# First layer norm moved to the ScalarE square root, with the opening order of ScalarE and VectorE and the queue of the small parameter loads rearranged

A Trainium2 kernel in raw Bass, reviewed for correctness before it was run.

## The reference

~~~python
import numpy as np
import jax
import jax.numpy as jnp
def _softmax(x, axis=-1):
    return jax.nn.softmax(x, axis=axis)
def _gelu(x):
    return jax.nn.gelu(x, approximate=True)
def _silu(x):
    return jax.nn.silu(x)
def _sigmoid(x):
    return jax.nn.sigmoid(x)
def _layernorm(x, axis=-1, eps=1e-05):
    m = jnp.mean(x, axis=axis, keepdims=True)
    v = jnp.var(x, axis=axis, keepdims=True)
    return (x - m) / jnp.sqrt(v + eps)
def _scatter_add(tgt, idx, src, axis=0):
    return tgt.at[idx].add(src)
def _segment_sum(src, seg, n):
    return jax.ops.segment_sum(src, seg, n)
kernel_name = 'mk_perceiver_d1_seqx_r2_88ca54'
def setup_inputs(seed: int=0):
    np.random.seed(seed)
    _w = jnp.asarray
    def _rec_inputs():
        import jax
        import jax.numpy as jnp
        _rk = jax.random.key(seed)
        x = -0.0003929 + 0.9999 * jax.random.normal(jax.random.fold_in(_rk, 1), (8, 64, 512), jnp.float32)
        _lenS = 64 - jax.random.randint(jax.random.fold_in(_rk, 7), (8,), 0, max(1, 64 // 4) + 1, jnp.int32)
        _lenS2 = 512 - jax.random.randint(jax.random.fold_in(_rk, 8), (8,), 0, max(1, 512 // 4) + 1, jnp.int32)
        _ctx_1024P = jax.random.normal(jax.random.fold_in(_rk, 11), (8, 16, 512), jnp.float32)
        _ctx_1024c = jax.random.dirichlet(jax.random.fold_in(_rk, 511), 0.3 * jnp.ones((16,), jnp.float32), (8, 512))
        _ctx_1024t = jnp.einsum('bsk,bkd->bsd', _ctx_1024c, _ctx_1024P)
        _ctx_1024t = _ctx_1024t * jax.lax.rsqrt(jnp.mean(jnp.square(_ctx_1024t)) + 1e-12) * 0.953939
        ctx_1024 = -1.39393e-06 + 0.999914 * (_ctx_1024t + 0.3 * jax.random.normal(jax.random.fold_in(_rk, 611), (8, 512, 512), jnp.float32))
        return (x, ctx_1024)
    x, ctx_1024 = _rec_inputs()
    def _L0_xattn_setup():
        import jax, jax.numpy as jnp
        import numpy as np
        B, C_LEN, Q_LEN, D = (8, 1024, 256, 512)
        key = jax.random.key(seed)
        ks = jax.random.split(key, 10)
        scale = 1.0 / np.sqrt(D)
        return {'c': jax.random.normal(ks[0], (B, C_LEN, D), dtype=jnp.float32), 'q': jax.random.normal(ks[1], (B, Q_LEN, D), dtype=jnp.float32), 'w_cq': jax.random.normal(ks[2], (D,), dtype=jnp.float32) * scale, 'b_cq': jax.random.normal(ks[3], (), dtype=jnp.float32) * scale, 'w_c': jax.random.normal(ks[4], (D,), dtype=jnp.float32) * scale, 'b_c': jax.random.normal(ks[5], (), dtype=jnp.float32) * scale, 'w_q': jax.random.normal(ks[6], (D,), dtype=jnp.float32) * scale, 'b_q': jax.random.normal(ks[7], (), dtype=jnp.float32) * scale, 'W_l': jax.random.normal(ks[8], (D, 4 * D), dtype=jnp.float32) * (1.0 / np.sqrt(4 * D)), 'b_l': jax.random.normal(ks[9], (D,), dtype=jnp.float32) * (1.0 / np.sqrt(4 * D))}
    _L0_xattn_all = _L0_xattn_setup()
    _L0_xattn_in = {k: v for k, v in _L0_xattn_all.items() if k in ('w_cq', 'b_cq', 'w_c', 'b_c', 'w_q', 'b_q', 'W_l', 'b_l')}
    del _L0_xattn_all
    def _L0_attn_setup():
        import jax, jax.numpy as jnp
        import numpy as np
        import math
        D_MODEL = 512
        NUM_HEADS = 16
        HEAD_DIM = D_MODEL // NUM_HEADS
        B, S = (2, 1024)
        def _causal_attn(q, k, v):
            scale = 1.0 / math.sqrt(q.shape[-1])
            scores = jnp.einsum('bthd,bshd->bhts', q, k) * scale
            t = q.shape[1]
            mask = jnp.tril(jnp.ones((t, t), dtype=bool))
            scores = jnp.where(mask, scores, -jnp.inf)
            attn = jax.nn.softmax(scores, axis=-1)
            return jnp.einsum('bhts,bshd->bthd', attn, v)
        key = jax.random.key(seed)
        ks = jax.random.split(key, 7)
        sc = 0.02
        return {'x': jax.random.normal(ks[0], (B, S, D_MODEL), dtype=jnp.float32), 'Wqkv_w': jax.random.normal(ks[1], (3 * D_MODEL, D_MODEL), dtype=jnp.float32) * sc, 'Wqkv_b': jnp.zeros((3 * D_MODEL,), dtype=jnp.float32), 'conv_w': jax.random.normal(ks[2], (D_MODEL, D_MODEL, 3), dtype=jnp.float32) * sc, 'conv_b': jnp.zeros((D_MODEL,), dtype=jnp.float32), 'out_w': jax.random.normal(ks[3], (D_MODEL, D_MODEL), dtype=jnp.float32) * sc, 'out_b': jnp.zeros((D_MODEL,), dtype=jnp.float32)}
    _L0_attn_all = _L0_attn_setup()
    _L0_attn_in = {k: v for k, v in _L0_attn_all.items() if k in ('Wqkv_w', 'Wqkv_b', 'conv_w', 'conv_b', 'out_w', 'out_b')}
    del _L0_attn_all
    def _L0_ffn_setup():
        import jax, jax.numpy as jnp
        import numpy as np
        B, S, D, E, F = (2, 512, 512, 14, 1024)
        key = jax.random.key(seed)
        k0, k1, k2, k3 = jax.random.split(key, 4)
        h = jax.random.normal(k0, (B, S, D), jnp.float32)
        gate_w = jax.random.normal(k1, (E, D), jnp.float32) * 0.02
        w1 = jax.random.normal(k2, (E, D, F), jnp.float32) * (1.0 / np.sqrt(D).astype(np.float32))
        b1 = jnp.zeros((E, F), jnp.float32)
        w2 = jax.random.normal(k3, (E, F, D), jnp.float32) * (1.0 / np.sqrt(F).astype(np.float32))
        b2 = jnp.zeros((E, D), jnp.float32)
        return {'h': h, 'gate_w': gate_w, 'w1': w1, 'b1': b1, 'w2': w2, 'b2': b2}
    _L0_ffn_all = _L0_ffn_setup()
    _L0_ffn_in = {k: v for k, v in _L0_ffn_all.items() if k in ('gate_w', 'w1', 'b1', 'w2', 'b2')}
    del _L0_ffn_all
    return {'x': x, 'ctx_1024': ctx_1024, 'L0_xattn_w_cq': _L0_xattn_in['w_cq'], 'L0_xattn_b_cq': _L0_xattn_in['b_cq'], 'L0_xattn_w_c': _L0_xattn_in['w_c'], 'L0_xattn_b_c': _L0_xattn_in['b_c'], 'L0_xattn_w_q': _L0_xattn_in['w_q'], 'L0_xattn_b_q': _L0_xattn_in['b_q'], 'L0_xattn_W_l': _L0_xattn_in['W_l'], 'L0_xattn_b_l': _L0_xattn_in['b_l'], 'L0_attn_Wqkv_w': _L0_attn_in['Wqkv_w'], 'L0_attn_Wqkv_b': _L0_attn_in['Wqkv_b'], 'L0_attn_conv_w': _L0_attn_in['conv_w'], 'L0_attn_conv_b': _L0_attn_in['conv_b'], 'L0_attn_out_w': _L0_attn_in['out_w'], 'L0_attn_out_b': _L0_attn_in['out_b'], 'L0_ffn_gate_w': _L0_ffn_in['gate_w'], 'L0_ffn_w1': _L0_ffn_in['w1'], 'L0_ffn_b1': _L0_ffn_in['b1'], 'L0_ffn_w2': _L0_ffn_in['w2'], 'L0_ffn_b2': _L0_ffn_in['b2']}
def reference(x, ctx_1024, L0_xattn_w_cq, L0_xattn_b_cq, L0_xattn_w_c, L0_xattn_b_c, L0_xattn_w_q, L0_xattn_b_q, L0_xattn_W_l, L0_xattn_b_l, L0_attn_Wqkv_w, L0_attn_Wqkv_b, L0_attn_conv_w, L0_attn_conv_b, L0_attn_out_w, L0_attn_out_b, L0_ffn_gate_w, L0_ffn_w1, L0_ffn_b1, L0_ffn_w2, L0_ffn_b2):
    import jax
    import jax.numpy as jnp
    def _L0_xattn_ref(c, q, w_cq, b_cq, w_c, b_c, w_q, b_q, W_l, b_l):
        import jax, jax.numpy as jnp
        import numpy as np
        B, C_LEN, Q_LEN, D = (8, 1024, 256, 512)
        cq = jnp.einsum('bcd,bqd,d->bcq', c, q, w_cq) + b_cq
        s = (c @ w_c + b_c)[:, :, None] + (q @ w_q + b_q)[:, None, :] + cq
        a = jax.nn.softmax(s, axis=2)
        c2q_att = jnp.einsum('bcq,bqd->bcd', a, q)
        b_att = jax.nn.softmax(jnp.max(s, axis=2), axis=1)
        q2c_att = jnp.einsum('bc,bcd->bd', b_att, c)[:, None, :]
        x = jnp.concatenate([c, c2q_att, c * c2q_att, c * q2c_att], axis=-1)
        z = x @ W_l.T + b_l
        return z
    def _L0_attn_ref(x, Wqkv_w, Wqkv_b, conv_w, conv_b, out_w, out_b):
        import jax, jax.numpy as jnp
        import numpy as np
        import math
        D_MODEL = 512
        NUM_HEADS = 16
        HEAD_DIM = D_MODEL // NUM_HEADS
        B, S = (2, 1024)
        def _causal_attn(q, k, v):
            scale = 1.0 / math.sqrt(q.shape[-1])
            scores = jnp.einsum('bthd,bshd->bhts', q, k) * scale
            t = q.shape[1]
            mask = jnp.tril(jnp.ones((t, t), dtype=bool))
            scores = jnp.where(mask, scores, -jnp.inf)
            attn = jax.nn.softmax(scores, axis=-1)
            return jnp.einsum('bhts,bshd->bthd', attn, v)
        b, s, d = x.shape
        qkv = x @ Wqkv_w.T + Wqkv_b
        qkv = qkv.reshape(b, s, 3, NUM_HEADS, HEAD_DIM)
        q, k, v = (qkv[:, :, 0], qkv[:, :, 1], qkv[:, :, 2])
        ctx = _causal_attn(q, k, v)
        ctx_c = ctx.reshape(b, s, d).transpose(0, 2, 1)
        conv_out = jax.lax.conv_general_dilated(ctx_c, conv_w, window_strides=(1,), padding=[(1, 1)], dimension_numbers=('NCH', 'OIH', 'NCH')) + conv_b[None, :, None]
        q2 = conv_out.transpose(0, 2, 1).reshape(b, s, NUM_HEADS, HEAD_DIM)
        ctx2 = _causal_attn(q2, k, v)
        out = ctx2.reshape(b, s, d) @ out_w.T + out_b
        return out
    def _L0_ffn_ref(h, gate_w, w1, b1, w2, b2):
        import jax, jax.numpy as jnp
        import numpy as np
        B, S, D, E, F = (2, 512, 512, 14, 1024)
        Bb, Ss, Dd = h.shape
        x = h.reshape(Bb * Ss, Dd)
        logits = x @ gate_w.T
        probs = jax.nn.softmax(logits, axis=-1)
        top2_p, top2_i = jax.lax.top_k(probs, 2)
        w = top2_p / jnp.maximum(top2_p.sum(-1, keepdims=True), 1e-10)
        hh = jnp.einsum('nd,edf->nef', x, w1) + b1
        hh = jax.nn.gelu(hh, approximate=False)
        all_out = jnp.einsum('nef,efd->ned', hh, w2) + b2
        n = jnp.arange(x.shape[0])
        out0 = all_out[n, top2_i[:, 0]]
        out1 = all_out[n, top2_i[:, 1]]
        moe_out = w[:, 0:1] * out0 + w[:, 1:2] * out1
        result = jnp.clip(x + moe_out, -100.0, 100.0).reshape(Bb, Ss, Dd)
        return result
    x = x + _L0_xattn_ref(_layernorm(x, axis=-1), ctx_1024, L0_xattn_w_cq, L0_xattn_b_cq, L0_xattn_w_c, L0_xattn_b_c, L0_xattn_w_q, L0_xattn_b_q, L0_xattn_W_l, L0_xattn_b_l)
    x = x + _L0_attn_ref(_layernorm(x, axis=-1), L0_attn_Wqkv_w, L0_attn_Wqkv_b, L0_attn_conv_w, L0_attn_conv_b, L0_attn_out_w, L0_attn_out_b)
    x = x + _L0_ffn_ref(_layernorm(x, axis=-1), L0_ffn_gate_w, L0_ffn_w1, L0_ffn_b1, L0_ffn_w2, L0_ffn_b2)
    return x
_drawn_inputs = setup_inputs
def setup_inputs(seed=0):
    import zlib
    import numpy as np
    out = dict(_drawn_inputs(seed))
    spreads = {'L0_attn_Wqkv_b': (0.0, 0.1),
     'L0_attn_conv_b': (0.0, 2.0),
     'L0_attn_out_b': (0.0, 0.1),
     'L0_ffn_b1': (0.0, 0.372),
     'L0_ffn_b2': (0.0, 0.1)}
    factors = {'L0_attn_conv_w': 6.044}
    for name, (base, spread) in spreads.items():
        noise = np.random.default_rng([zlib.crc32(name.encode()), seed]).standard_normal(out[name].shape)
        drawn = base * np.exp(spread * noise) if base else spread * noise
        out[name] = jnp.asarray(drawn.astype(out[name].dtype))
    for name, factor in factors.items():
        out[name] = (out[name] * factor).astype(out[name].dtype)
    return out
~~~

## The kernel before

This version passed the check below.

Parts that the change does not touch are left out, as marked.

~~~python
from contextlib import ExitStack
import concourse.bass as bass
from concourse import mybir
F32 = mybir.dt.float32
F32R = mybir.dt.float32r
I32 = mybir.dt.int32
U32 = mybir.dt.uint32
BF16 = mybir.dt.bfloat16
ALU = mybir.AluOpType
ACT = mybir.ActivationFunctionType
AX = mybir.AxisListType
P = 128
B, S = 8, 64
D = 512
Q = 512
KT = D // P
N = B * S
NT = N // P
H, DH = 16, 32
HR = P // DH
E, F = 14, 1024
FT = F // P
MAX_BLOCKS = E + (2 * N - 1) // P + 1
OVER = MAX_BLOCKS - E
MORE = N // P - 1
ROW_BLOCKS = E + E * MORE + 1
EPS = 1e-5
MASKED = -1e30
CLIP = 100.0
CONSTS = 9
ROWS3 = 64 + E
SCORE_PARAMS = 4
PARAMS = 8
Q2C = 300
SCALE = float(DH) ** -0.5
def perceiver_kernel(nc, t, out):
    ctx = ExitStack()
    with ctx:
        def sb(name, shape, dt=F32):
            return ctx.enter_context(nc.sbuf_tensor(name, shape, dt))
        def overlaid(name, rounded_name, shape):
            with nc.sbuf_tensor(name, shape, F32) as plain:
                pass
            return plain, sb(rounded_name, shape, F32R)
        def sem(name):
            return ctx.enter_context(nc.semaphore(name))
        rows_dram = nc.dram_tensor("rows_dram", [ROW_BLOCKS * P, D], F32).ap()
# ... lines 48 to 106 left out
        PAIR = KT * B // 2 * (S + 2)
# ... lines 108 to 110 left out
        CONV_ORDER = (2, 0, 1)
# ... lines 112 to 146 left out
        G = 3 * FT // 4
        CH = G // 2
# ... lines 149 to 172 left out
        banks = ctx.enter_context(nc.psum_tensor("banks", [P, 8, 512], F32))
        pb = [banks[:, i, :] for i in range(8)]
        Z = pb[0:4]
        SC, TR, CQ, MI = pb[4:8]
        FB, PT, TB, PS, PO = pb[0:2], pb[2:4], pb[4], banks[:, 5:7, :], pb[7]
        LG = pb[6][:, 0:E]
        CNT = pb[5]
        HALF = (pb[4][:, 0:D // 2], pb[5][:, 0:D // 2])
        HP, HT, XT, YP = (pb[0:2], pb[2:4]), pb[4:6], pb[6], pb[7]
        XF = pb[2:4]
# ... lines 183 to 235 left out
        def tile(n):
            return slice(n * P, (n + 1) * P)
        def turn_bank(l, n):
            return TB if l == 2 else Z[n] if l == 1 or n >= 2 else (TR, CQ)[n]
        def out_bank(w):
            return TB if w else PO
        BEFORE = [("qk", 0, f) for f in range(0, 2 * KT, 2)]
        FILLS = BEFORE + [("v", 0), ("qk", 1, 0), ("qk", 1, 2), ("qk", 1, 4), ("qk", 1, 6),
# ... lines 244 to 247 left out
        def conv_half(i):
            return CONV_ORDER[i // 2], slice(2 * (i % 2), 2 * (i % 2) + 2), slice(
                KT * CONV_ORDER[i // 2] + 2 * (i % 2), KT * CONV_ORDER[i // 2] + 2 * (i % 2) + 2)
        def pieces(part, n):
            return parts_ahead[:, n - 1] if part == 0 and n else parts[:, part]
        def source(part, n):
# ... lines 254 to 261 left out
        WL_ORDER = (0, 3, 1, 2)
# ... lines 263 to 270 left out
        def _(sp):
            def load_x(n):
                sp.dma_start(x_res[:, n, :], t["x"][tile(n), :]).then_inc(x_in[n], 16)
            def load_ctxT(n):
                if n:
# ... lines 276 to 370 left out
            for n in range(NT):
                if n < NT // 2:
                    sp.wait_ge(final_ready, n + 1)
                else:
                    sp.wait_ge(final_last, n + 1 - NT // 2)
                sp.dma_start(out[tile(n), :], got[:, n, 0, :]).then_inc(out_stored, 16)
            sp.wait_ge(out_stored, 16 * NT)
        @block.scalar
        def _(act):
            for i in range(2):
                act.dma_start(wl[:, wl_half(i), :], t["wlT"][2 * P * i:2 * P * (i + 1), :].rearrange(
                    "(k p) n -> p k n", p=P)).then_inc(wl_first_in[i], 16)
            for dst, src in ((wcq, "wcqT"), (wq, "wqT")):
                act.dma_start(dst[:, :], t[src]).then_inc(widths_in, 16)
            act.dma_start(wc[:, :], t["wcT"]).then_inc(score_params_in, 16)
            for i, name in enumerate(("b_cq", "b_c", "b_q")):
                act.dma_start(scal[:, i:i + 1], t[name].to_broadcast([P, 1])).then_inc(score_params_in, 16)
            def copy_cT(l, n):
                act.wait_ge(cT_psum, NT * l + n + 1)
                nc.scalar.activation((c_hi if l == 1 else cT)[:, :, tile(n)], turn_bank(l, n)[:, :].rearrange(
                    "p (k n) -> p k n", k=KT), ACT.Copy).then_inc(cT_ready, 1)
            def widen_first():
                act.wait_ge(widths_in, 32)
                act.wait_ge(cT_ready, 1)
                for k in range(KT):
                    nc.scalar.activation(cwT[:, k, tile(0)], cT[:, k, tile(0)], ACT.Identity, bias=wq[:, k:k + 1],
                                         scale=wcq[:, k:k + 1]).then_inc(cw_ready, 1)
            def high_wl(i):
                act.wait_ge(wl_in[WL_ORDER[i // 2]] if i > 1 else wl_first_in[i], 16)
                nc.scalar.activation(wl_hi[:, wl_half(i), :], wl[:, wl_half(i), :], ACT.Copy).then_inc(wl_high, 1)
            def high_part(part, n):
                if part == 0:
                    act.wait_ge(cT_ready, n + 1)
                elif part == 1:
                    act.wait_ge(c2qT_ready, n + 1)
                elif part == 2:
                    act.wait_ge(cc_ready, n + 1)
                    if n:
                        act.wait_ge(z_psum, n)
                else:
                    act.wait_ge(cqT_ready, n + 1)
                nc.scalar.activation(pieces(part, n)[:, 0], source(part, n), ACT.Copy).then_inc(part_high[part], 1)
            def exp_scores(n):
                act.wait_ge(nmax_ready, n + 1)
                if n:
                    act.wait_ge(aT_psum, n)
                nc.scalar.activation(att[:, :], SC[:, :], ACT.Exp, bias=nmax[:, n:n + 1],
                                     accum_out=asum[:, n:n + 1]).then_inc(exp_done, 1)
            def turn_weights(n):
# ... lines 420 to 422 left out
                nc.scalar.activation(attT[:, :, :], TR[:, :].rearrange("p (k n) -> p k n", k=KT),
                                     ACT.Copy).then_inc(aT_ready, 1)
            def exp_maxima(n):
                act.wait_ge(msub_ready, n + 1)
                nc.scalar.activation(mT[:, :, :], mT[:, :, :], ACT.Exp).then_inc(mexp_done, 1)
            def copy_c2qT(n):
                act.wait_ge(c2qT_psum, n + 1)
                nc.scalar.activation(c2qT, TR[:, :].rearrange("p (k n) -> p k n", k=KT),
                                     ACT.Copy).then_inc(c2qT_ready, 1)
            def high_qkv(i):
                if i == 0:
                    act.wait_ge(wqkv_in, 16)
                    act.wait_ge(first_psum, NT)
                elif i == 4:
                    act.wait_ge(z_psum, NT)
                nc.scalar.activation(sixth_hi(i), wqkv[:, :, sixth(i)], ACT.Copy).then_inc(qkv_high, 1)
            high_wl(0)
            copy_cT(0, 0)
            high_part(0, 0)
            high_wl(1)
            widen_first()
            copy_cT(0, 1)
            high_part(0, 1)
            exp_scores(0)
            for n in range(2, NT):
                copy_cT(0, n)
                high_part(0, n)
            turn_weights(0)
            exp_maxima(0)
            for i in range(2, 6):
                high_wl(i)
            copy_c2qT(0)
            high_part(1, 0)
            high_part(3, 0)
            high_wl(6)
            high_wl(7)
            exp_scores(1)
            for n in range(1, NT):
# ... lines 461 to 473 left out
                if n == NT - 2:
                    act.wait_ge(zero_made, 2)
                    act.dma_start(rows_dram.rearrange("(b p) d -> p b d", p=P),
                                  zero_rows.unsqueeze(1).to_broadcast([P, ROW_BLOCKS, D])).then_inc(rows_zeroed, 16)
            high_part(2, NT - 1)
            def take(g):
# ... lines 480 to 482 left out
                if what == "v":
                    nc.scalar.activation(vN[:, n, :], bank[:, :], ACT.Copy).then_inc(fill_taken, 1)
                    act.wait_ge(fill_taken, g + 1)
                    act.sem_inc(v_ready, 1)
                    return
                if what == "conv":
                    f = FILLS[g][2]
                    nc.scalar.activation(qT[:, f, 2 * P * n:2 * P * (n + 1)],
                                         bank[:, 0:2 * P], ACT.Identity,
                                         bias=conv_b[:, f:f + 1]).then_inc(fill_taken, 1)
                    return
                for i in range(2):
# ... lines 495 to 504 left out
            def copy_prT(m):
# ... lines 506 to 508 left out
                for i in range(2):
                    nc.scalar.activation(prT[:, m % 2, 4 * i:4 * i + 4, :],
                                         PT[i][:, :].rearrange("p (c n) -> p c n", n=P),
                                         ACT.Copy).then_inc(pT_ready, 1)
            def high_conv(i):
                if i == 0:
                    act.wait_ge(conv_in, 16)
                tap, ks, tiles = conv_half(i)
                nc.scalar.activation(conv_hi[tap][:, ks, :], conv[:, tiles, :], ACT.Copy).then_inc(conv_high, 1)
            def split_ahead(b, parts):
                for k in parts:
                    act.wait_ge(ahead_in[2 * b + k // 2], 16)
                    nc.scalar.activation(ahead_hi[b][k], ahead_raw[b][k], ACT.Copy).then_inc(hi_ready, 1)
            def split_hi(u, arrived, loaded, parts):
                act.wait_ge(arrived, loaded)
                for k in parts:
                    nc.scalar.activation(w1_hi[:, u, k * F:(k + 1) * F], w1[:, u, k * F:(k + 1) * F],
                                         ACT.Copy).then_inc(hi_ready, 1)
            def exp_logits(n):
                act.wait_ge(top_ready, n + 1)
# ... lines 529 to 556 left out
            take(piece("v", 3))
            exponentials(3)
            copy_prT(2)
            take(piece("conv", 0, 0))
            take(piece("conv", 0, 1))
            split_ahead(0, range(2))
            copy_prT(3)
            split_ahead(0, range(2, 3))
            take(piece("conv", 0, 2))
            take(piece("conv", 0, 3))
            split_ahead(0, range(3, KT))
            def root(n):
                act.wait_ge(var_ready, n)
                nc.scalar.activation(sd[:, n:n + 1], mv[:, n, 1:2], ACT.Sqrt, bias=eps[:, 0:1]) \
                    .then_inc(root_ready, 1)
            take(piece("conv", 1, 0))
            exponentials(4)
            take(piece("conv", 1, 1))
            take(piece("conv", 1, 2))
            exponentials(5)
            copy_prT(4)
            take(piece("conv", 1, 3))
            split_ahead(1, range(1))
            exponentials(6)
            copy_prT(5)
# ... lines 582 to 596 left out
            def gelu(b, u, loaded, first=False):
# ... lines 598 to 606 left out
                if not first:
                    act.wait_ge(gelu_half, b + 1)
                    nc.scalar.activation(h_hi[u], hT[:, u, 0:G, :], ACT.Copy).then_inc(h_high, 1)
            def high_w2(b, u, loaded):
                act.wait_ge(w2_in[u], loaded)
                for i in range(CH):
                    at = slice(2 * i * D, 2 * (i + 1) * D)
                    nc.scalar.activation(w2_hi[u][i], w2[:, u, at], ACT.Copy).then_inc(w2_high, 1)
            def store_first(b, u):
                act.wait_ge(y_taken, b + 2)
                act.dma_start(rows_dram[b * P:(b + 1) * P, :], ysb[:, u, :]).then_inc(y_free[u], 16)
            def store_y(b, u, turn=None):
                row = rows_of(act, b)
                if turn is not None:
                    act.wait_ge(y_psum, b + 3)
                    act.wait_ge(y_free[u], 16 * turn)
                    nc.scalar.activation(ysb[:, u, :], YP[:, :], ACT.Copy).then_inc(y_taken, 1)
                act.wait_ge(y_taken, b + 2)
                act.dma_start(rows_dram.rearrange("(b p) d -> b p d", p=P)[bass.ds(row, 1)]
# ... lines 626 to 652 left out
            last = act.value_load(pairs_i[0:1, 1:2], min_val=E // 2 - 1, max_val=MAX_BLOCKS // 2 - 1)
            gelu(2 * last + 1, 1, 16 * last + 16, True)
            act.wait_ge(y_free[1], 16 * last + 16)
            for c in range(2):
                act.wait_ge(half_psum, c + 1)
                nc.scalar.activation(ysb[:, 1, c * D // 2:(c + 1) * D // 2], HALF[c], ACT.Copy).then_inc(half_taken, 1)
                if c == 0:
                    act.wait_ge(lastT_psum, 2)
                    nc.scalar.activation(last_wT[:, 1], XT[:, :].rearrange("p (t n) -> p t n", t=NT),
                                         ACT.Copy).then_inc(half_taken, 1)
        @block.gpsimd
        def _(pool):
            nc.gpsimd.memset(ident[:, :], 0.0).then_inc(pool_step, 1)
            nc.gpsimd.memset(before[:, :], 1.0).then_inc(pool_step, 1)
            nc.gpsimd.memset(causal[:, :], 0.0).then_inc(pool_step, 1)
            pool.wait_ge(pool_step, 3)
            nc.gpsimd.affine_select(out=ident[:, :], in_=ident[:, :], pattern=[[-1, P]], compare_op=ALU.not_equal,
                                    fill=1.0, base=0, channel_multiplier=1).then_inc(consts, 1)
            pool.wait_ge(consts, 1)
            nc.gpsimd.affine_select(out=before[:, :], in_=before[:, :], pattern=[[1, P]], compare_op=ALU.is_gt,
                                    fill=0.0, base=0, channel_multiplier=-1).then_inc(consts, 1)
            for j in range(2):
                pool.wait_ge(consts, 2 + j)
                v = causal[S * j:S * (j + 1), :]
                nc.gpsimd.affine_select(out=v, in_=v, pattern=[[-1, S]], compare_op=ALU.is_ge, fill=MASKED,
                                        base=0, channel_multiplier=1).then_inc(consts, 1)
            pool.wait_ge(consts, 4)
            nc.gpsimd.memset(ones[:, :], 1.0).then_inc(consts, 1)
            nc.gpsimd.memset(ones_bf[:, :], 1.0).then_inc(consts, 1)
            nc.gpsimd.memset(batt[:, :, :], 0.0).then_inc(consts, 1)
            nc.gpsimd.iota(expert_row_i[:, :], pattern=[[1, E]], base=0, channel_multiplier=0).then_inc(consts, 1)
            pool.wait_ge(consts, CONSTS - 1)
            nc.gpsimd.iota(over_row_i[:, :], pattern=[[1, OVER]], base=1, channel_multiplier=0).then_inc(consts, 1)
            nc.gpsimd.memset(zero_rows, 0.0).then_inc(zero_made, 1)
            nc.gpsimd.memset(b2_r[:, :].bitcast(F32), 0.0).then_inc(zero_made, 1)
            pool.wait_ge(s_psum, 1)
            for dst, src in ((qkv_b, "qkv_bT"), (conv_b, "conv_bT")):
                pool.dma_start(dst[:, :], t[src]).then_inc(params_in, 16)
            pool.dma_start(bl_row[:, :], t["b_l"].to_broadcast([P, D])).then_inc(params_in, 16)
            pool.dma_start(ob_row[:, :], t["out_b"].to_broadcast([P, D])).then_inc(params_in, 16)
            pool.dma_start(gate[:, :, :], t["gateT"].rearrange("(k p) e -> p k e", p=P)).then_inc(params_in, 16)
            pool.wait_ge(zero_made, 2)
            for i in range(3):
                pool.dma_start(b2_sb[32 * i:32 * i + E, :], t["b2"]).then_inc(params_in, 16)
            for u in range(2):
                pool.dma_start(b1_sb[:, u, :], t["b1T"][u]).then_inc(b1_in[u], 16)
            def norm_probabilities(m):
                pool.wait_ge(hrec_ready, m + 1)
                nc.gpsimd.tensor_tensor(prb[:, m % 2], prb[:, m % 2],
                                        hrec[:, m % 2, :].unsqueeze(2).to_broadcast([P, H, S]),
                                        ALU.mult).then_inc(pr_ready, 1)
            for i in range(4, 6):
                pool.wait_ge(qkv_high, i + 1)
                nc.gpsimd.tensor_tensor(wqkv_lo[:, :, sixth(i)], wqkv[:, :, sixth(i)],
                                        sixth_hi(i).bitcast(F32), ALU.subtract).then_inc(pool_low, 1)
            pool.wait_ge(z_psum, NT)
            pool.wait_ge(rows_zeroed, 16)
# ... lines 710 to 723 left out
            for n in range(NT):
                pool.wait_ge(slots_ready, n + 1)
                for c in range(2):
                    pool.indirect_dma_start(rows_dram, bass.IndirectOffsetOnAxis(ap=slot_i[:, c, n:n + 1], axis=0),
                                            cn[:, n, :], None).then_inc(scattered, 16)
            for u in range(2):
                nc.gpsimd.memset(ysb[:, u, :], 0.0).then_inc(y_free[u], 16)
# ... lines 731 to 746 left out
            for n in range(NT // 2):
                pool.wait_ge(clipped, n + 1)
                nc.gpsimd.tensor_tensor(got[:, n, 0, :], got[:, n, 0, :], x_res[:, n, :], ALU.add) \
                    .then_inc(final_ready, 1)
        @block.vector
        def _(dve):
            step = [0]
            def link(ins):
                step[0] += 1
                ins.then_inc(dve_step, 1)
                dve.wait_ge(dve_step, step[0])
            def variance(n):
                link(nc.vector.bn_stats(st[:, n, :], x_res[:, n, :]))
                nc.vector.bn_aggr(mv[:, n, :], st[:, n, :]).then_inc(var_ready, 1)
            def norm_by_root(n):
                dve.wait_ge(root_ready, n)
                link(nc.vector.reciprocal(rstd[:, n:n + 1], sd[:, n:n + 1]))
                nc.vector.tensor_scalar(cn[:, n, :], x_res[:, n, :], mv[:, n, 0:1], rstd[:, n:n + 1],
                                        ALU.subtract, ALU.mult).then_inc(normed, 1)
            def norm(n):
                link(nc.vector.bn_stats(st[:, n, :], x_res[:, n, :]))
                var, r, h = mv[:, n, 1:2], rstd[:, n:n + 1], sd[:, n:n + 1]
                link(nc.vector.bn_aggr(mv[:, n, :], st[:, n, :]))
                link(nc.vector.tensor_scalar(var, var, EPS, None, ALU.add))
                link(nc.vector.tensor_scalar(r.bitcast(I32), var.bitcast(I32), -0.5, 1597463007.0, ALU.mult, ALU.add))
                scale = 1.0
                for _ in range(3):
                    link(nc.vector.tensor_scalar(h, r, r, var, ALU.mult, ALU.mult))
                    link(nc.vector.scalar_tensor_tensor(r, h, 3.0 * scale * scale, r, ALU.subtract, ALU.mult))
                    scale = -2.0 * scale ** 3
                link(nc.vector.tensor_scalar(r, r, 1.0 / scale, None, ALU.mult))
                nc.vector.tensor_scalar(cn[:, n, :], x_res[:, n, :], mv[:, n, 0:1], r,
                                        ALU.subtract, ALU.mult).then_inc(normed, 1)
            def norm_others():
                rest = slice(1, NT)
                var, r, h = mv[:, rest, 1], rstd[:, rest], sd[:, rest]
                for n in range(1, NT):
                    dve.wait_ge(x_in[n], 16)
                    link(nc.vector.bn_stats(st[:, n, :], x_res[:, n, :]))
                    link(nc.vector.bn_aggr(mv[:, n, :], st[:, n, :]))
                link(nc.vector.tensor_scalar(var, var, EPS, None, ALU.add))
                link(nc.vector.tensor_scalar(r.bitcast(I32), var.bitcast(I32), -0.5, 1597463007.0, ALU.mult, ALU.add))
                scale = 1.0
                for _ in range(3):
                    link(nc.vector.tensor_tensor(h, r, r, ALU.mult))
                    link(nc.vector.tensor_tensor(h, h, var, ALU.mult))
                    link(nc.vector.scalar_tensor_tensor(r, h, 3.0 * scale * scale, r, ALU.subtract, ALU.mult))
                    scale = -2.0 * scale ** 3
                link(nc.vector.tensor_scalar(r, r, 1.0 / scale, None, ALU.mult))
            def normalise(n):
                nc.vector.tensor_scalar(cn[:, n, :], x_res[:, n, :], mv[:, n, 0:1], rstd[:, n:n + 1],
                                        ALU.subtract, ALU.mult).then_inc(normed, 1)
            dve.wait_ge(x_in[0], 16)
            norm(0)
            def widen(n):
                dve.wait_ge(cT_ready, n + 1)
                for k in range(KT):
                    nc.vector.tensor_scalar(cwT[:, k, tile(n)], cT[:, k, tile(n)], wcq[:, k:k + 1], wq[:, k:k + 1],
                                            ALU.mult, ALU.add).then_inc(cw_ready, 1)
            def score_maxima(n):
                dve.wait_ge(s_psum, n + 1)
                nc.vector.tensor_reduce(nmax[:, n:n + 1], SC[:, :], AX.X, ALU.max, negate=True) \
                    .then_inc(nmax_ready, 1)
            def token_sums(n):
                dve.wait_ge(r_psum, n + 1)
                dve.wait_ge(nmax_ready, n + 1)
                link(nc.vector.scalar_tensor_tensor(msum[:, n:n + 1], nmax[:, n:n + 1], -1.0, MI[:, 0:1],
                                                    ALU.mult, ALU.add))
                nc.vector.tensor_scalar(msum[:, n:n + 1], msum[:, n:n + 1], bsum[:, 0:1], None, ALU.add) \
                    .then_inc(m_ready, 1)
            def token_maxima(n):
# ... lines 818 to 820 left out
                nc.vector.tensor_tensor(mT[:, :, :], mT[:, :, :], mmax[:, :].unsqueeze(2).to_broadcast([1, 2, S]),
                                        ALU.subtract).then_inc(msub_ready, 1)
            def token_shares(n):
                dve.wait_ge(exp_done, n + 1)
# ... lines 825 to 841 left out
            def low_part(part, n):
                dve.wait_ge(part_high[part], n + 1)
                nc.vector.tensor_tensor(pieces(part, n)[:, 1], source(part, n), pieces(part, n)[:, 0].bitcast(F32),
                                        ALU.subtract).then_inc(part_low[part], 1)
            def low_wl(i):
                dve.wait_ge(wl_high, i + 1)
                nc.vector.tensor_tensor(wl_lo[:, wl_half(i), :], wl[:, wl_half(i), :],
                                        wl_hi[:, wl_half(i), :].bitcast(F32), ALU.subtract).then_inc(wl_low, 1)
            def low_qkv(i):
                dve.wait_ge(qkv_high, i + 1)
                nc.vector.tensor_tensor(wqkv_lo[:, :, sixth(i)], wqkv[:, :, sixth(i)],
                                        sixth_hi(i).bitcast(F32), ALU.subtract).then_inc(qk_low, 1)
            def times_batch_sum(n):
                dve.wait_ge(q2c_psum, n + 1)
# ... lines 856 to 866 left out
            def add_z(n):
                dve.wait_ge(z_psum, n + 1)
                link(nc.vector.tensor_tensor(x_res[:, n, :], Z[n][:, :], x_res[:, n, :], ALU.add))
                norm(n)
            def low_c(n):
                dve.wait_ge(cT_ready, NT + n + 1)
                nc.vector.tensor_tensor(c_lo[:, :, tile(n)], turn_bank(1, n)[:, :].rearrange("p (k n) -> p k n", k=KT),
                                        c_hi[:, :, tile(n)].bitcast(F32), ALU.subtract).then_inc(c_low, 1)
            def add_bias(n):
                dve.wait_ge(normed, n + 1)
                link(nc.vector.tensor_tensor(x_res[:, n, :], x_res[:, n, :], bl_row[:, :], ALU.add))
            def split_b2():
                low, spare = b2_sb[32:32 + E, :], c_hi[32:32 + E, 0, :]
                link(nc.vector.tensor_copy(spare, low))
                link(nc.vector.tensor_tensor(b2_r[32:32 + E, :], low, spare.bitcast(F32), ALU.subtract))
                for at in (0, 64):
                    link(nc.vector.tensor_copy(b2_r[at:at + E, :], b2_sb[at:at + E, :]))
            low_wl(0)
            low_part(0, 0)
            low_wl(1)
            norm_others()
            for n in range(1, NT):
                normalise(n)
            score_maxima(0)
            low_part(0, 1)
            dve.wait_ge(score_params_in, 16 * SCORE_PARAMS)
            link(nc.vector.tensor_reduce(bsum[:, :], scal[:, :], AX.X, ALU.add))
            token_sums(0)
            low_part(0, 2)
            widen(1)
            token_maxima(0)
            low_part(0, 3)
            token_shares(0)
            norm_sums(0)
            put_shares(0)
            low_wl(2)
            low_wl(3)
            low_wl(4)
# ... lines 905 to 945 left out
            add_z(NT - 2)
            dve.wait_ge(consts, CONSTS)
            link(nc.vector.tensor_copy(ident_bf[:, :], ident[:, :]))
            link(nc.vector.tensor_copy(before_bf[:, :], before[:, :]))
            link(nc.vector.tensor_copy(causal_bf[:, :, :], causal[:, :].unsqueeze(1).to_broadcast([P, 8, S])))
            link(nc.vector.tensor_copy(expert_row[:, :], expert_row_i[:, :]))
            link(nc.vector.tensor_copy(over_row[:, :], over_row_i[:, :]))
            link(nc.vector.tensor_scalar(offset[:, :], expert_row[:, :], float(P), None, ALU.mult))
            link(nc.vector.tensor_scalar(beyond[:, :], expert_row[:, :], float(P * (MORE - 1)), float(P * (E - 1)),
                                         ALU.mult, ALU.add))
            link(nc.vector.tensor_scalar(level[:, :], over_row[:, 0:MORE], float(P), None, ALU.mult))
            link(nc.vector.memset(zero_bf[:, :], 0.0))
            link(nc.vector.memset(eps[:, :], EPS))
            low_c(NT - 2)
            add_z(NT - 1)
            low_c(NT - 1)
            def softmax(m):
                u = m % 2
                dve.wait_ge(sc_psum, m + 1)
                if m >= 2:
                    dve.wait_ge(pexp_done, m - 1)
                scores = PS.rearrange("p b (g k) -> p (b g) k", k=S)
                link(nc.vector.tensor_reduce(hmax[:, :], scores, AX.X, ALU.max))
                nc.vector.tensor_tensor(sco[:, u], scores, hmax[:, :].unsqueeze(2).to_broadcast([P, H, S]),
                                        ALU.subtract).then_inc(sub_ready, 1)
            def sums(m):
                dve.wait_ge(pexp_done, m + 1)
                if m >= 2:
                    dve.wait_ge(pr_ready, m - 1)
                link(nc.vector.tensor_reduce(hsum[:, m % 2, :], prb[:, m % 2], AX.X, ALU.add))
                nc.vector.reciprocal(hrec[:, m % 2, :], hsum[:, m % 2, :]).then_inc(hrec_ready, 1)
            def take_out(m):
                n = m % NT
                dve.wait_ge(o_psum, 2 * m + 2)
                for w in range(2):
# ... lines 981 to 984 left out
                    else:
                        dst = cT[:, w:KT:2, tile(n)].rearrange("p h (b s) -> p h b s", b=2)
                    nc.vector.tensor_tensor(dst, src, bias, ALU.add).then_inc(o_ready, 1)
                if m >= NT:
                    return
                for w in range(2):
                    dve.wait_ge(o_ready, 2 * m + w + 1)
                    for hp in range(2):
                        k, b = w + 2 * hp, 2 * (n % 2)
                        at = 2 * P * w + P * hp
                        nc.vector.scalar_tensor_tensor(
                            o_lo[n // 2][:, k, b:b + 2, 1:S + 1],
                            out_bank(w)[:, at:at + P].rearrange("p (b s) -> p b s", b=2),
                            qkv_b[:, 2 * KT + k:2 * KT + k + 1],
                            o_hi[:, k, 2 * n:2 * n + 2, 1:S + 1].bitcast(F32), ALU.add, ALU.subtract).then_inc(o_low, 1)
            def low_conv(i):
                dve.wait_ge(conv_high, i + 1)
                tap, ks, tiles = conv_half(i)
                nc.vector.tensor_tensor(conv_lo[:, tiles, :], conv[:, tiles, :], conv_hi[tap][:, ks, :].bitcast(F32),
                                        ALU.subtract).then_inc(conv_low, 1)
            def add_out_bias(n):
                dve.wait_ge(normed, 2 * NT)
# ... lines 1007 to 1024 left out
            def after_choice(n):
                nc.vector.tensor_scalar(lneg[:, n:n + 1], top[:, n, 0:1], -1.0, None, ALU.mult).then_inc(top_ready, 1)
                if n + 1 < NT:
                    dve.wait_ge(sel_ready, n + 1)
# ... lines 1029 to 1055 left out
            def place_rest():
# ... lines 1057 to 1067 left out
                link(nc.vector.tensor_reduce(slot_k[:, :, rest], slots_c, AX.X, ALU.add))
                nc.vector.tensor_copy(slot_i[:, :, rest], slot_k[:, :, rest]).then_inc(slots_ready, NT - 1)
            def list_blocks():
                upto = cnt[:, NT - 1, E:2 * E]
# ... lines 1072 to 1120 left out
            def split_lo(b, u, parts, done=0):
                for i, k in enumerate(parts):
                    dve.wait_ge(hi_ready, KT * b + done + i + 1)
                    part = slice(k * F, (k + 1) * F)
                    nc.vector.tensor_tensor(w1_lo[:, u, part], w1[:, u, part], w1_hi[:, u, part].bitcast(F32),
                                            ALU.subtract).then_inc(lo_ready, 1)
            def split_lo_ahead(b, parts):
                for k in parts:
                    dve.wait_ge(hi_ready, KT * b + k + 1)
                    nc.vector.tensor_tensor(ahead[b][k], ahead_raw[b][k], ahead_hi[b][k].bitcast(F32),
                                            ALU.subtract).then_inc(lo_ready, 1)
            def take_xT(b, u):
                dve.wait_ge(xT_psum, b + 1)
# ... lines 1134 to 1273 left out
            nc.vector.tensor_tensor(wselT[64:ROWS3, :, :], turned[64:ROWS3], wselT[64:ROWS3, :, :].bitcast(F32),
                                    ALU.subtract).then_inc(wselT_psum, 1)
            for count, n in ((h_low, 2), (w2_low, 2 * CH)):
                dve.sem_inc(count, n)
# ... lines 1278 to 1310 left out
            for n in range(NT):
                close(n)
                if n >= NT // 2:
                    y = got[:, n, 0, :]
                    dve.wait_ge(clipped, n + 1)
                    nc.vector.tensor_tensor(y, y, x_res[:, n, :], ALU.add).then_inc(final_last, 1)
        @block.tensor
        def _(pe):
            mm = nc.tensor.matmul
            def transposes(bank, src):
                for k in range(KT):
                    ins = nc.tensor.transpose(bank[:, tile(k)], src[:, tile(k)], ident[:, :])
                return ins
            def turn_normed(l, n):
                pe.wait_ge(normed, NT * l + n + 1)
                transposes(turn_bank(l, n), cn[:, n, :]).then_inc(cT_psum, 1)
            pe.wait_ge(consts, CONSTS)
            def scores(n):
# ... lines 1329 to 1337 left out
            def project(n, part, ks=range(KT)):
                pe.wait_ge(part_high[part], n + 1)
                high, low = pieces(part, n)[:, 0], pieces(part, n)[:, 1]
                for k in ks:
# ... lines 1342 to 1353 left out
            def row_terms(n):
                if n:
                    pe.wait_ge(q2c_taken, n)
                else:
                    pe.wait_ge(score_params_in, 16 * SCORE_PARAMS)
                for k in range(KT):
                    ins = mm(MI[:, 0:1], cT[:, k, tile(n)], wc[:, k:k + 1], start=(k == 0), stop=(k == KT - 1))
# ... lines 1361 to 1368 left out
            def attend(n):
# ... lines 1370 to 1373 left out
                else:
                    pe.wait_ge(cT_ready, 2)
                for k in range(KT):
                    for j in range(2):
# ... lines 1378 to 1451 left out
            def fill(*slot, parts=(0, 1)):
# ... lines 1453 to 1460 left out
                if what == "qk":
                    pe.wait_ge(cT_ready, NT + 2 * n + 2)
                    pe.wait_ge(qk_low, slot[2] // 2 + 1)
                    tokens = slice(2 * P * n, 2 * P * (n + 1))
# ... lines 1465 to 1520 left out
            def outputs(m):
                n, u = m % NT, m % 2
                pe.wait_ge(pT_ready, 2 * m + 2)
                if m >= 2 * NT - 2:
                    pe.wait_ge(cT_ready, 2 * NT + 1)
                if m:
                    pe.wait_ge(o_ready, 2 * m)
# ... lines 1528 to 1556 left out
            def turn_gate(n):
                pe.wait_ge(normed, 2 * NT + n + 1)
                if n:
                    pe.wait_ge(cT_ready, 2 * NT + n)
                pe.wait_ge(o_ready, 2 * (NT + min(2 * n + 2, NT)))
                transposes(TB, cn[:, n, :]).then_inc(cT_psum, 1)
            def gate_logits(n):
                pe.wait_ge(cT_ready, 2 * NT + n + 1)
                pe.wait_ge(sub_ready, 2 * NT)
                if n:
# ... lines 1567 to 1704 left out
            def turn_hidden(b):
# ... lines 1706 to 1710 left out
                ins.then_inc(hT_psum, 1)
            def output(b, u, loaded, between=None):
                pe.wait_ge(gelu_done, b + 1)
                pe.wait_ge(w2_in[u], loaded)
# ... lines 1715 to 1724 left out
                ins.then_inc(y_psum, 1)
            def split_output(onto, b, u, at, width, between=None):
                for f in range(G, FT):
                    mm(onto, hT[:, u, f, :], w2[:, u, f * D + at:f * D + at + width], start=(f == G), stop=False)
# ... lines 1729 to 1812 left out
_NAMES = ["x", "ctx", "ctxT", "wcqT", "wqT", "wcT", "b_cq", "b_c", "b_q", "wlT", "b_l", "wqkvT", "qkv_bT", "convT",
          "conv_bT", "woT", "out_b", "gateT", "w1", "b1T", "w2", "b2"]
def kernel(x, ctx_1024, L0_xattn_w_cq, L0_xattn_b_cq, L0_xattn_w_c, L0_xattn_b_c, L0_xattn_w_q, L0_xattn_b_q,
# ... lines 1816 to 1840 left out
    for name in _NAMES:
        a = np.ascontiguousarray(laid[name])
        arrays["in_" + name] = a
        t[name] = nc.dram_tensor("in_" + name, a.shape, mybir.dt.from_np(a.dtype), kind="ExternalInput").ap()
    out = nc.dram_tensor("out", [N, D], F32, kind="ExternalOutput").ap()
# ... lines 1846 to 1849 left out
~~~

## The change

The change shortens the start of the kernel. The first layer norm's inverse roots come from a ScalarE `Sqrt` with `eps` as bias and a VectorE reciprocal, in place of the chain of Newton steps. Two throwaway activations into `steps` bring the Sqrt and Exp tables in early. The small score-parameter loads move from the ScalarE queue to the GpSimd queue, and the first rounded operand of the projection is taken straight from the PSUM transpose, so that ScalarE and VectorE reach the first matmuls sooner.

~~~diff
--- before.py
+++ after.py
@@ -379,13 +379,8 @@
         def _(act):
             for i in range(2):
                 act.dma_start(wl[:, wl_half(i), :], t["wlT"][2 * P * i:2 * P * (i + 1), :].rearrange(
                     "(k p) n -> p k n", p=P)).then_inc(wl_first_in[i], 16)
-            for dst, src in ((wcq, "wcqT"), (wq, "wqT")):
-                act.dma_start(dst[:, :], t[src]).then_inc(widths_in, 16)
-            act.dma_start(wc[:, :], t["wcT"]).then_inc(score_params_in, 16)
-            for i, name in enumerate(("b_cq", "b_c", "b_q")):
-                act.dma_start(scal[:, i:i + 1], t[name].to_broadcast([P, 1])).then_inc(score_params_in, 16)
             def copy_cT(l, n):
                 act.wait_ge(cT_psum, NT * l + n + 1)
                 nc.scalar.activation((c_hi if l == 1 else cT)[:, :, tile(n)], turn_bank(l, n)[:, :].rearrange(
                     "p (k n) -> p k n", k=KT), ACT.Copy).then_inc(cT_ready, 1)
@@ -397,8 +392,21 @@
                                          scale=wcq[:, k:k + 1]).then_inc(cw_ready, 1)
             def high_wl(i):
                 act.wait_ge(wl_in[WL_ORDER[i // 2]] if i > 1 else wl_first_in[i], 16)
                 nc.scalar.activation(wl_hi[:, wl_half(i), :], wl[:, wl_half(i), :], ACT.Copy).then_inc(wl_high, 1)
+            def high_first():
+                act.wait_ge(cT_psum, 1)
+                nc.scalar.activation(pieces(0, 0)[:, 0], turn_bank(0, 0)[:, :].rearrange("p (k n) -> p k n", k=KT),
+                                     ACT.Copy).then_inc(part_high[0], 1)
+            def first_roots():
+                act.wait_ge(var_ready, 1)
+                nc.scalar.activation(steps[:, 0:1], eps[:, 0:1], ACT.Sqrt)
+                act.wait_ge(var_ready, 2)
+                nc.scalar.activation(sd[:, 0:1], mv[:, 0, 1:2], ACT.Sqrt, bias=eps[:, 0:1]).then_inc(root_ready, 1)
+            def other_roots():
+                act.wait_ge(var_ready, 3)
+                nc.scalar.activation(sd[:, 1:NT], mv[:, 1:NT, 1], ACT.Sqrt, bias=eps[:, 0:1]).then_inc(root_ready, 1)
+                nc.scalar.activation(steps[:, 1:2], eps[:, 0:1], ACT.Exp)
             def high_part(part, n):
                 if part == 0:
                     act.wait_ge(cT_ready, n + 1)
                 elif part == 1:
@@ -435,13 +443,15 @@
                     act.wait_ge(first_psum, NT)
                 elif i == 4:
                     act.wait_ge(z_psum, NT)
                 nc.scalar.activation(sixth_hi(i), wqkv[:, :, sixth(i)], ACT.Copy).then_inc(qkv_high, 1)
+            first_roots()
             high_wl(0)
+            high_wl(1)
+            high_first()
             copy_cT(0, 0)
-            high_part(0, 0)
-            high_wl(1)
             widen_first()
+            other_roots()
             copy_cT(0, 1)
             high_part(0, 1)
             exp_scores(0)
             for n in range(2, NT):
@@ -565,9 +575,9 @@
             take(piece("conv", 0, 2))
             take(piece("conv", 0, 3))
             split_ahead(0, range(3, KT))
             def root(n):
-                act.wait_ge(var_ready, n)
+                act.wait_ge(var_ready, 3 + n)
                 nc.scalar.activation(sd[:, n:n + 1], mv[:, n, 1:2], ACT.Sqrt, bias=eps[:, 0:1]) \
                     .then_inc(root_ready, 1)
             take(piece("conv", 1, 0))
             exponentials(4)
@@ -661,8 +671,10 @@
                     nc.scalar.activation(last_wT[:, 1], XT[:, :].rearrange("p (t n) -> p t n", t=NT),
                                          ACT.Copy).then_inc(half_taken, 1)
         @block.gpsimd
         def _(pool):
+            for dst, src in ((wcq, "wcqT"), (wq, "wqT")):
+                pool.dma_start(dst[:, :], t[src]).then_inc(widths_in, 16)
             nc.gpsimd.memset(ident[:, :], 0.0).then_inc(pool_step, 1)
             nc.gpsimd.memset(before[:, :], 1.0).then_inc(pool_step, 1)
             nc.gpsimd.memset(causal[:, :], 0.0).then_inc(pool_step, 1)
             pool.wait_ge(pool_step, 3)
@@ -682,8 +694,11 @@
             nc.gpsimd.memset(batt[:, :, :], 0.0).then_inc(consts, 1)
             nc.gpsimd.iota(expert_row_i[:, :], pattern=[[1, E]], base=0, channel_multiplier=0).then_inc(consts, 1)
             pool.wait_ge(consts, CONSTS - 1)
             nc.gpsimd.iota(over_row_i[:, :], pattern=[[1, OVER]], base=1, channel_multiplier=0).then_inc(consts, 1)
+            pool.dma_start(wc[:, :], t["wcT"]).then_inc(score_params_in, 16)
+            for i, name in enumerate(("b_cq", "b_c", "b_q")):
+                pool.dma_start(scal[:, i:i + 1], t[name].to_broadcast([P, 1])).then_inc(score_params_in, 16)
             nc.gpsimd.memset(zero_rows, 0.0).then_inc(zero_made, 1)
             nc.gpsimd.memset(b2_r[:, :].bitcast(F32), 0.0).then_inc(zero_made, 1)
             pool.wait_ge(s_psum, 1)
             for dst, src in ((qkv_b, "qkv_bT"), (conv_b, "conv_bT")):
@@ -758,9 +773,9 @@
             def variance(n):
                 link(nc.vector.bn_stats(st[:, n, :], x_res[:, n, :]))
                 nc.vector.bn_aggr(mv[:, n, :], st[:, n, :]).then_inc(var_ready, 1)
             def norm_by_root(n):
-                dve.wait_ge(root_ready, n)
+                dve.wait_ge(root_ready, 2 + n)
                 link(nc.vector.reciprocal(rstd[:, n:n + 1], sd[:, n:n + 1]))
                 nc.vector.tensor_scalar(cn[:, n, :], x_res[:, n, :], mv[:, n, 0:1], rstd[:, n:n + 1],
                                         ALU.subtract, ALU.mult).then_inc(normed, 1)
             def norm(n):
@@ -776,29 +791,28 @@
                     scale = -2.0 * scale ** 3
                 link(nc.vector.tensor_scalar(r, r, 1.0 / scale, None, ALU.mult))
                 nc.vector.tensor_scalar(cn[:, n, :], x_res[:, n, :], mv[:, n, 0:1], r,
                                         ALU.subtract, ALU.mult).then_inc(normed, 1)
-            def norm_others():
-                rest = slice(1, NT)
-                var, r, h = mv[:, rest, 1], rstd[:, rest], sd[:, rest]
+            def variance_first():
+                nc.vector.memset(eps[:, :], EPS).then_inc(var_ready, 1)
+                dve.wait_ge(x_in[0], 16)
+                link(nc.vector.bn_stats(st[:, 0, :], x_res[:, 0, :]))
+                nc.vector.bn_aggr(mv[:, 0, :], st[:, 0, :]).then_inc(var_ready, 1)
+            def variance_others():
                 for n in range(1, NT):
                     dve.wait_ge(x_in[n], 16)
                     link(nc.vector.bn_stats(st[:, n, :], x_res[:, n, :]))
-                    link(nc.vector.bn_aggr(mv[:, n, :], st[:, n, :]))
-                link(nc.vector.tensor_scalar(var, var, EPS, None, ALU.add))
-                link(nc.vector.tensor_scalar(r.bitcast(I32), var.bitcast(I32), -0.5, 1597463007.0, ALU.mult, ALU.add))
-                scale = 1.0
-                for _ in range(3):
-                    link(nc.vector.tensor_tensor(h, r, r, ALU.mult))
-                    link(nc.vector.tensor_tensor(h, h, var, ALU.mult))
-                    link(nc.vector.scalar_tensor_tensor(r, h, 3.0 * scale * scale, r, ALU.subtract, ALU.mult))
-                    scale = -2.0 * scale ** 3
-                link(nc.vector.tensor_scalar(r, r, 1.0 / scale, None, ALU.mult))
+                    ins = nc.vector.bn_aggr(mv[:, n, :], st[:, n, :])
+                    if n < NT - 1:
+                        link(ins)
+                ins.then_inc(var_ready, 1)
             def normalise(n):
                 nc.vector.tensor_scalar(cn[:, n, :], x_res[:, n, :], mv[:, n, 0:1], rstd[:, n:n + 1],
                                         ALU.subtract, ALU.mult).then_inc(normed, 1)
-            dve.wait_ge(x_in[0], 16)
-            norm(0)
+            variance_first()
+            dve.wait_ge(root_ready, 1)
+            link(nc.vector.reciprocal(rstd[:, 0:1], sd[:, 0:1]))
+            normalise(0)
             def widen(n):
                 dve.wait_ge(cT_ready, n + 1)
                 for k in range(KT):
                     nc.vector.tensor_scalar(cwT[:, k, tile(n)], cT[:, k, tile(n)], wcq[:, k:k + 1], wq[:, k:k + 1],
@@ -881,11 +895,14 @@
                 link(nc.vector.tensor_tensor(b2_r[32:32 + E, :], low, spare.bitcast(F32), ALU.subtract))
                 for at in (0, 64):
                     link(nc.vector.tensor_copy(b2_r[at:at + E, :], b2_sb[at:at + E, :]))
             low_wl(0)
+            low_wl(1)
+            dve.wait_ge(cT_ready, 1)
             low_part(0, 0)
-            low_wl(1)
-            norm_others()
+            variance_others()
+            dve.wait_ge(root_ready, 2)
+            link(nc.vector.reciprocal(rstd[:, 1:NT], sd[:, 1:NT]))
             for n in range(1, NT):
                 normalise(n)
             score_maxima(0)
             low_part(0, 1)
@@ -954,9 +971,8 @@
             link(nc.vector.tensor_scalar(beyond[:, :], expert_row[:, :], float(P * (MORE - 1)), float(P * (E - 1)),
                                          ALU.mult, ALU.add))
             link(nc.vector.tensor_scalar(level[:, :], over_row[:, 0:MORE], float(P), None, ALU.mult))
             link(nc.vector.memset(zero_bf[:, :], 0.0))
-            link(nc.vector.memset(eps[:, :], EPS))
             low_c(NT - 2)
             add_z(NT - 1)
             low_c(NT - 1)
             def softmax(m):
~~~

## The check

The check is the build for the chip, then a run in the instruction-level simulator with its race detector on. The run must end, and the outputs must be finite and agree with the reference within bounds. The ways it can end:

A. it passes
B. a data race: two accesses to the same memory (SBUF, PSUM or DRAM) that nothing orders, a PSUM bank conflict among them
C. a semaphore race: a wait that different increments can meet, or an increment or clear that is not ordered with a wait and can change what the wait sees
D. deadlock or hang: instructions wait on each other for ever, whether the build finds the cycle, the simulator stops, or the run times out
E. NaN or inf turns up in an output or on the way
F. wrong values: finite, but they differ from the reference by more than the check allows
G. a read of memory that was never written or still holds another tile's data, or an access out of bounds
H. the build refuses the kernel: no space, an operand or instruction that the hardware rules do not allow, or a check of the builder such as low-precision accumulation
I. the chip stops the program with an error

## The review, before the run

**Counts of `var_ready`.** VectorE raises it at the `eps` memset (1), the tile 0 `bn_aggr` (2) and the last `bn_aggr` of `variance_others` (3). ScalarE waits for 1, 2 and 3 in that order. The third norm's `variance(n)` then gives 4, 5, 6 for n = 1..3, and `root` now waits for `3 + n`. All increments come from one in-order engine.

**Counts of `root_ready`.** `first_roots` gives 1 and `other_roots` gives 2. VectorE waits for 1 and 2, and `norm_by_root` waits for `2 + n`, which `root(n)` supplies as 3, 4, 5. The offsets agree.

**`mv`, `sd`, `rstd`.** `normalise(0)` reads `mv[:, 0, 0:1]`, whose `bn_aggr` is not linked on VectorE. The path is `bn_aggr` → `var_ready` 2 → Sqrt → `root_ready` 1 → VectorE, so the read is ordered. For tiles 1 and 2 `link(ins)` orders it, and for tile 3 the path is `var_ready` 3 → `root_ready` 2. Each reciprocal is linked before `normalise`. `mv[:, 1:NT, 1]` and `sd[:, 1:NT]` are both [128, 3].

**`eps`.** It is written once, at the head of VectorE, and ScalarE waits for `var_ready` 1 before its first read. The later memset is removed, so no second write meets `root`.

**`high_first`.** It waits for `cT_psum` 1 and reads TR as [P, KT, P], the shape that `high_part` wrote. `part_high[0]` = 1 no longer implies that `cT` holds tile 0. The only visible direct dependent is `low_part(0, 0)`, and it gets `dve.wait_ge(cT_ready, 1)`. On TensorE, `row_terms(0)` reads `cT`. Its order should come from `cw_ready`, raised after `widen_first` waited for `cT_ready`, or from `part_low`. For tiles 1 to 3 `high_part` still waits for `cT_ready`.

**PSUM bank TR.** ScalarE reads it twice, in queue order. The next TensorE write there turns `att`, which needs `exp_scores(0)`, later on the same ScalarE queue. No bank conflict is seen.

**`wcq`, `wq`.** Two loads give 32, and `widen_first` waits for 32. VectorE's `widen(1)` has no `widths_in` wait. It waits for `cT_ready` 2, raised by `copy_cT(0, 1)` behind `widen_first`, so the loads are ordered.

**`score_params_in`.** Four loads give 64, as both waits require. GpSimd issues them before `pool.wait_ge(s_psum, 1)`, so the scores cannot wait for a load stuck behind them. The loads do not transpose, so the GpSimd queue may carry them.

**Deadlock.** ScalarE in `other_roots` needs `var_ready` 3. VectorE reaches it after `low_wl(0)`, `low_wl(1)` and `low_part(0, 0)`. These need `wl_high` 2, `part_high[0]` 1 and `cT_ready` 1, all earlier on ScalarE. `widen_first` also precedes `other_roots`, so TensorE has `cw_ready` 4 for the first scores. The old `copy_cT(0, 1)` already needed all of `x_in` through `norm_others`, so the new wait adds no dependence on the SP loads.

**Numerics.** sqrt(var + eps) followed by a reciprocal replaces a Newton inverse root of the same quantity. The third norm already uses this form for tiles 1 to 3. The high part rounds the same PSUM values that `cT` copies, so high plus low still rebuilds `cT`.

**Least trust: `steps`.** Its allocation is not shown. The two throwaway writes, `steps[:, 0:1]` and `steps[:, 1:2]`, raise no semaphore. They need a [128, ≥2] tensor that is idle at the start. The constant set-up that is visible does not fill `steps`, so it looks like late routing scratch. Later ScalarE increments such as `exp_done` follow both writes in a strict FIFO queue, and VectorE waits on them long before routing. A view laid over an early buffer, or a hidden wait on `var_ready` or `root_ready` that kept its old number, would break this.

Chances: A 83%, B 6%, C 2%, D 2%, E 1%, F 2%, G 1%, H 3%, I 0%.

Forecast: A

## The result

The version passed the check. It also gave the right result on a Trainium2 chip.

## An earlier try

An earlier version of this change failed with a data race:

~~~text
PsumBankConflict: PSUM bank conflict (core 0): DVE READ(banks) and the earlier Activation READ(banks) both use PSUM bank 5, partitions 0-31, and nothing orders them: the earlier instruction is Activation instruction #8 and engine DVE is only synchronized with Activation instructions through #7. Two engines may not access one 2048-byte PSUM bank within the same 32-partition quadrant at the same time, reads included and whether or not their bytes overlap (here partitions 0-127 on Activation and 0-127 on DVE): the bank is one single-ported RAM per partition and the hardware does not arbitrate. On trn2 the NEFF runs to completion and NRT reports TRAINIUM_NC_ERROR_TYPE_PSUM_COLLISION (NRT_EXEC_COMPLETED_WITH_ERR, code 1004), a colliding read can return corrupted data and a colliding Activation or DVE write is mostly dropped; measured for every pairing of a PE write, an Activation read or write and a DVE read or write in one block, clean across quadrants and across banks. Order the two with a semaphore wait, or put them on different banks. (neuron-cc's scheduler fences such pairs, in a pass concourse does not run; Tile serializes the accesses to each PSUM bank.)
[cut]
~~~

From that version to this one:

~~~diff
--- before.py
+++ after.py
@@ -889,25 +889,22 @@
             def add_bias(n):
                 dve.wait_ge(normed, n + 1)
                 link(nc.vector.tensor_tensor(x_res[:, n, :], x_res[:, n, :], bl_row[:, :], ALU.add))
             def split_b2():
                 low, spare = b2_sb[32:32 + E, :], c_hi[32:32 + E, 0, :]
                 link(nc.vector.tensor_copy(spare, low))
                 link(nc.vector.tensor_tensor(b2_r[32:32 + E, :], low, spare.bitcast(F32), ALU.subtract))
                 for at in (0, 64):
                     link(nc.vector.tensor_copy(b2_r[at:at + E, :], b2_sb[at:at + E, :]))
-            def low_first():
-                dve.wait_ge(part_high[0], 1)
-                nc.vector.tensor_tensor(pieces(0, 0)[:, 1], turn_bank(0, 0)[:, :].rearrange("p (k n) -> p k n", k=KT),
-                                        pieces(0, 0)[:, 0].bitcast(F32), ALU.subtract).then_inc(part_low[0], 1)
             low_wl(0)
             low_wl(1)
-            low_first()
+            dve.wait_ge(cT_ready, 1)
+            low_part(0, 0)
             variance_others()
             dve.wait_ge(root_ready, 2)
             link(nc.vector.reciprocal(rstd[:, 1:NT], sd[:, 1:NT]))
             for n in range(1, NT):
                 normalise(n)
             score_maxima(0)
             low_part(0, 1)
             dve.wait_ge(score_params_in, 16 * SCORE_PARAMS)
             link(nc.vector.tensor_reduce(bsum[:, :], scal[:, :], AX.X, ALU.add))
~~~

## Which parts matter

Each of these was run through the same check:

- the change without its part at lines 665 to 686 (from `nc.gpsimd.memset(ident[:, :], 0.0).then_inc(pool_step, 1)`) of the kernel before: deadlocked ("DeadlockException: Deadlock detected! / simulate(): machine quiescent with 12 timeline(s) still parked — deadlock: /   core 0 I-1062: parked on SemWait { wait: SyncWait { sync_type: semaphore, id: 149, ant_name: Some("root_ready"), wait_mode: sem_ge_imm, wait_value: Some(2), wait_reg: None }, receive_overhead_ns: 7 }")

## Why

**PSUM bank 5.** `SC, TR, CQ, MI = pb[4:8]` makes TR bank 5, and `turn_bank(0, 0)` is TR. ScalarE now reads it twice: first in `high_first`, then in `copy_cT(0, 0)`. The earlier try had VectorE read it as well. Its `low_first` waited only for `dve.wait_ge(part_high[0], 1)` and then read `turn_bank(0, 0)`.

That wait is met when `high_first` ends, while `copy_cT(0, 0)` may still be reading. The tool reported the pair "DVE READ(banks)" and "Activation READ(banks)" on bank 5, with Activation #8 against a synchronisation through #7. ScalarE's program order fits: two `wl` DMA starts, two Sqrt activations, `high_wl(0)`, `high_wl(1)`, `high_first`, `copy_cT(0, 0)`. With waits not counted, `high_first` is #7 and `copy_cT(0, 0)` is #8.

This version puts `dve.wait_ge(cT_ready, 1)` before `low_part(0, 0)`. Only the end of `copy_cT(0, 0)` raises that count to 1, so both ScalarE reads of TR are over. The lines of `source` are left out, but the order holds whether it gives `cT` or the bank.

The wait carries a second duty if `source(0, 0)` is `cT`. In the old order `high_part(0, 0)` itself waited for `cT_ready`, so `part_high[0]` implied a written `cT`. `high_first` raises it before the copy, so that implication is gone. Dropping the new wait should leave the read of `cT` unordered. This is not run.

**The small loads.** The change takes them off the ScalarE queue and adds them to the GpSimd queue. One run kept the rest of the change and left out the GpSimd part, so no engine loaded `wcq` and `wq`. It deadlocked with a timeline parked on `root_ready` at 2.

The waiter is VectorE: after `low_part(0, 0)` and `variance_others()` it reaches `dve.wait_ge(root_ready, 2)`. The holder is ScalarE, whose order is `copy_cT(0, 0)`, `widen_first()`, `other_roots()`. In `widen_first` it stands at `act.wait_ge(widths_in, 32)`, with nothing to raise `widths_in`. It never reaches `other_roots`, which would give the second `root_ready`. The message as printed names only `root_ready`; the step back to `widths_in` is read from the code. In the full change two loads of 16 give the 32.

**The root counts.** `var_ready` goes 1 (`eps`), 2 (tile 0), 3 (last of the other tiles), and ScalarE waits for these in order. `root_ready` gives 1 and 2 at the start. The later users were moved by the same amounts: `act.wait_ge(var_ready, 3 + n)` and `dve.wait_ge(root_ready, 2 + n)`. With the old numbers the `root` waits for n up to 3, and those of `norm_by_root` for n of 1 and 2, would already be met by the opening norm, and `root` could read `mv` too early. This is not run.

**`eps` and `steps`.** `eps` is written once, before the first Sqrt, under `var_ready` 1. The two throwaway writes to `steps` raise no semaphore. The pass shows that they fit and that the race detector found no conflict. It does not show what `steps` shares memory with.

**Numerics.** Outputs agree with the reference, so the Sqrt and reciprocal are accurate enough here, and taking the rounded high part from PSUM did not spoil the result within the check's bounds.

The evidence does not settle which of the other waits are necessary, nor whether the change is faster.

## On a chip

The version gave the right result on a Trainium2 chip. The Trainium skill's "ScalarE: Activation LUTs" page gives `sqrt` a loose generation budget of 65536 ULP and advises checking the error empirically. Nothing shown gives the chip's timing.

## The review in hindsight

The forecast was right. The deciding step was to see that `part_high[0]` = 1 "no longer implies that `cT` holds tile 0" and to close it with `dve.wait_ge(cT_ready, 1)`. That line and `low_part(0, 0)` replaced the `low_first()` that failed in the earlier try.

The deadlock paragraph also placed `widen_first` before `other_roots`. That is the order behind the deadlock in the run without the GpSimd loads, and the review counted those loads as 32 against 32.

There is one real gap. The paragraph on bank TR set ScalarE's reads only against "the next TensorE write". It did not ask whether VectorE reads the same bank, though two engines reading one bank also conflict, and that was the earlier fault. The wait the review quoted for `cT` covers this too, so the conclusion stands. `steps`, named as least trusted, caused no trouble.

## What to carry to other kernels

When a second reader of a PSUM bank is added, or reads are reordered, list every engine that reads the bank, not only the writers: two engines reading one bank and quadrant with nothing between them is a conflict. A wait on the first of two reads by the other engine does not cover the second; check which read's increment the wait counts. When loads move to another queue, count their increments there and follow the waiting engine's later work, because a missing load can show up as a hang on a different semaphore.
